# A change to a kernel

A Trainium2 kernel in raw Bass. Each change is traced through the code before it is run; then its result is given, and at the end why.

## The inputs

From the reference program:

~~~python
kernel_name = 'mk_adj_preln_d4_adj_r2_0ffb12'
~~~

The reference program's inputs, by name, type and shape:

~~~text
x: float32 [8, 2048, 128]
adj: float32 [2048, 2048]
L0_gnn_W: float32 [128, 128]
L1_gnn_W: float32 [128, 128]
L1_gnn_a: float32 [256, 1]
L2_gnn_Wg0: float32 [128, 128]
L2_gnn_bg0: float32 [128]
L2_gnn_Wg1: float32 [128, 128]
L2_gnn_bg1: float32 [128]
L2_gnn_Wih: float32 [4, 512, 128]
L2_gnn_Whh: float32 [4, 512, 128]
L2_gnn_bih: float32 [4, 512]
L2_gnn_bhh: float32 [4, 512]
L3_gnn_W1: float32 [256, 128]
L3_gnn_b1: float32 [256]
L3_gnn_g1: float32 [256]
L3_gnn_be1: float32 [256]
L3_gnn_W2: float32 [128, 256]
L3_gnn_b2: float32 [128]
L3_gnn_g2: float32 [128]
L3_gnn_be2: float32 [128]
~~~

## The kernel

This version passes the check below. Parts that the changes do not touch are left out, as marked.

~~~python
import concourse.bass as bass
from concourse import mybir
from contextlib import ExitStack
F32 = mybir.dt.float32
F32R = mybir.dt.float32r
U8 = mybir.dt.uint8
I32 = mybir.dt.int32
ALU = mybir.AluOpType
ACT = mybir.ActivationFunctionType
AX = mybir.AxisListType
P = 128
B, N, D = 8, 2048, 128
T = N // P
W = B * D
EPS = 1e-5
ALPHA = 0.2
# ... lines 17 to 19 left out
SPREAD = 40.0
CH = 4
CW = N // CH
RING = 4
class Tile:
    def __init__(self, off, i=None):
        self.off, self.i = off, i
    @property
    def n(self):
        return self.off if self.i is None else self.i * 2 + self.off
    @property
    def pair(self):
        return self.off // 2 if self.i is None else self.i + self.off // 2
    @property
    def par(self):
        return self.off % 2
    def __add__(self, k):
        return Tile(self.off + k, self.i)
    def __sub__(self, k):
        return Tile(self.off - k, self.i)
    def within(self, lo, hi):
        return self.i is not None or lo <= self.off < hi
# ... lines 42 to 49 left out
class Chain:
    def __init__(self, eng, sem, links):
        self.eng, self.sem, self.links = eng, sem, links
    def step(self, t):
        self.base, self.k = t * self.links, 0
    def link(self, ins):
        self.k += 1
        assert self.k <= self.links
        ins.then_inc(self.sem, 1)
        self.eng.wait_ge(self.sem, self.base + self.k)
def over(col, width):
    return col.unsqueeze(2).to_broadcast([col.shape[0], col.shape[1], width])
class Program:
    def __init__(self, nc, ctx):
        self.nc, self.ctx, self.live = nc, ctx, []
    def sem(self, name):
        self.live.append(self.nc.alloc_semaphore(name))
        return self.live[-1]
# ... lines 68 to 70 left out
            def _(pool):
                for sem in self.live:
                    pool.sem_clear(sem)
        for sem in self.live:
            self.nc.release_semaphore(sem)
        self.live = []
    def sems(self, name, n=2):
        return [self.sem(f"{name}{k}") for k in range(n)]
    def sb(self, ctx, name, shape, dt=F32):
        return ctx.enter_context(self.nc.sbuf_tensor(name, shape, dt))
    def ps(self, ctx, name, shape):
        return ctx.enter_context(self.nc.psum_tensor(name, shape, F32))
# ... lines 83 to 90 left out
        self.scale = prog.sb(ctx, f"{name}_scale", [P, blocks])
        self.shift = prog.sb(ctx, f"{name}_shift", [P, blocks])
        self.half = prog.sb(ctx, f"{name}_half", [P, blocks])
        self.own = prog.sem(f"{name}_own")
# ... lines 95 to 98 left out
    def vector(self, dve, t, x, later, part=None):
        lo, hi = part or (0, self.blocks)
        for b in range(lo, hi):
            last = dve.bn_stats(self.six[:, b], x[:, b])
        if hi < self.blocks:
            return
        chain = Chain(dve, self.own, 2)
        chain.step(t)
        chain.link(last)
        dve.memset(self.carrier[:, :], 0.0)
        for b in range(self.blocks):
            last = dve.bn_aggr(self.mv[:, b], self.six[:, b])
        chain.link(last)
        if later:
            dve.wait_ge(self.scaled, t)
        dve.tensor_scalar(self.minus_mean[:, :], self.mv[:, :, 0], -1.0, None, ALU.mult)
        dve.tensor_scalar(self.var_eps[:, :], self.mv[:, :, 1], EPS, None, ALU.add).then_inc(self.measured, 1)
# ... lines 116 to 126 left out
    def scalar(self, act, t, x, out, done, part=None):
        lo, hi = part or (0, self.blocks)
        if lo == 0:
            act.wait_ge(self.scaled, t + 1)
        for b in range(lo, hi):
            last = act.activation(out[:, b], x[:, b], ACT.Relu, bias=self.shift[:, b:b + 1],
                                  scale=self.scale[:, b:b + 1])
        if hi == self.blocks:
            last.then_inc(done, 1)
UPPER = [sum(T - k for k in range(t)) * P for t in range(T + 1)]
def degrees(prog, io, keep, up_d, lo_d, x_tiles, a_col, wc_t):
    nc = prog.nc
    XR = 3
    with ExitStack() as ctx:
# ... lines 141 to 147 left out
        scale = prog.sb(ctx, "d_scale", [P, T * B])
# ... lines 149 to 157 left out
        sem = lambda s: prog.sem(f"d_{s}")
# ... lines 159 to 161 left out
        measured, powered, own = sem("measured"), sem("powered"), sem("own")
# ... lines 163 to 165 left out
        GW = GT * B
        ident, ones = keep["ident"], keep["ones"]
        cut = lambda t: slice(UPPER[t], UPPER[t + 1])
        block = ctx.enter_context(nc.Block())
        @block.sync
        def _(sp):
            sp.dma_start(acol[:, :], a_col).then_inc(wa_in, 16)
            sp.dma_start(wct[:, :], wc_t).then_inc(wa_in, 16)
            for t in range(T):
                sp.dma_start(up[:, cut(t)], up_d[:, cut(t)]).then_inc(a_in[t], 16)
                sp.dma_start(lo[:, cut(t)], lo_d[:, cut(t)]).then_inc(a_in[t], 16)
                if t >= XR:
                    sp.wait_ge(stats_own, t - XR + 1)
                sp.dma_start(xt[:, t % XR], x_tiles[t]).then_inc(x_in[t % XR], 16)
        @block.gpsimd
        def _(pool):
            pool.memset(ident[:, :], 0.0).then_inc(set_up, 1)
            pool.memset(ones[:, :], 1.0).then_inc(set_up, 1)
            pool.wait_ge(set_up, 2)
            pool.affine_select(out=ident[:, :], in_=ident[:, :], compare_op=ALU.not_equal, fill=1.0,
                               base=0, pattern=[[-1, P]], channel_multiplier=1).then_inc(set_up, 1)
            pool.memset(keep["halves"][:, :], -0.5).then_inc(set_up, 1)
            pool.memset(half[:, :], -0.5).then_inc(set_up, 1)
            pool.wait_ge(set_up, 5)
            for g in range(GROUPS):
                pool.wait_ge(measured, g + 1)
                pool.tensor_tensor(scale[:, g * GW:(g + 1) * GW], var[:, g * GW:(g + 1) * GW],
                                   half[:, g * GW:(g + 1) * GW], ALU.pow).then_inc(powered, 1)
            pool.wait_ge(own, 4)
            pool.tensor_tensor(keep["dinv"][:, :], small[:, 1], keep["halves"][:, :], ALU.pow).then_inc(powered, 1)
        @block.scalar
        def _(act):
            for t in range(T):
                act.wait_ge(added, t + 1)
                act.activation(lo[:, cut(t)], up[:, cut(t)], ACT.Relu,
                               accum_out=sym[:, t:t + 1]).then_inc(relued, 1)
# ... lines 202 to 251 left out
        def _(pe):
            pe.wait_ge(wa_wide, 2)
            for k in range(2):
                pe.matmul(pw[:, k], wide_a[:, k], wct[:, :], start=True, stop=True).then_inc(wa_summed, 1)
            for t in range(T - 1):
                pe.wait_ge(relued, t + 1)
                for u in range(t + 1, T):
                    at = UPPER[t] + (u - t) * P
                    last = pe.matmul(pc[:, u:u + 1], lo[:, at:at + P], ones[:, 0:1], start=(t == 0 and u == 1),
                                     stop=(t == u - 1), skip_group_check=True)
            last.then_inc(columned, 1)
def laplacian(prog, io, keep, x_tiles, w_d):
    nc = prog.nc
    R = 3
    PIECES = CH * T
    with ExitStack() as ctx:
# ... lines 268 to 277 left out
        wsb = prog.sb(ctx, "l0_w", [P, D])
# ... lines 279 to 282 left out
        acc = prog.ps(ctx, "l0_acc", [P, B, CW])
        ident = keep["ident"]
        sem, sems = (lambda s: prog.sem(f"l0_{s}")), (lambda s, n: prog.sems(f"l0_{s}", n))
        raw_in, x_in, w_in = sems("raw_in", R), sems("x_in", 2), sem("w_in")
# ... lines 287 to 290 left out
        used, summed, copied, projected = sem("used"), sem("summed"), sems("copied", 2), sem("projected")
        relued, x_done, h_done, scored = sem("relued"), sem("x_done"), sem("h_done"), sem("scored")
        x_out, h_out = sems("x_out", CH), sem("h_out")
        own, deg_own, rs_turned, rs_copied, rs_out = sem("own"), sem("deg_own"), sem("rs_turned"), sem("rs_copied"), sem("rs_out")
        block = ctx.enter_context(nc.Block())
# ... lines 296 to 310 left out
        FINISH, ADD, NORMALISE, SCORE = 1, (2, 5, 8, 11), (3, 6, 9, 12), (4, 7, 10, 13)
# ... lines 312 to 423 left out
        def _(pool):
            ln.pool_setup(pool)
            for own_ln in ln_end:
                own_ln.pool_setup(pool)
            for t in range(T - CH):
                ln.pool(pool, t, h_done, t > 0)
            for own_ln in ln_end:
                own_ln.pool(pool, 0, h_done, False)
            pool.wait_ge(own, 3)
            pool.tensor_tensor(keep["dinv3"][:, :], keep["deg3"][:, :], keep["halves"][:, :], ALU.pow)
        @block.vector
        def _(dve):
            wa_own = Chain(dve, sem("wa_own"), 3)
            def add(gp):
# ... lines 438 to 446 left out
                if diagonal(gp):
                    at = s % CH * P
# ... lines 449 to 567 left out
def spread(prog, io, keep, name, jobs):
# ... lines 569 to 579 left out
    with ExitStack() as ctx:
# ... lines 581 to 589 left out
        row = prog.sb(ctx, n_("row"), [P, N])
        wsb = [prog.sb(ctx, n_(f"w{k}"), [P, j["w"].shape[1]]) for k, j in enumerate(jobs)]
# ... lines 592 to 594 left out
        acc = prog.ps(ctx, n_("acc"), [P, B, CW])
        ident = keep["ident"]
        sem, sems = (lambda s: prog.sem(n_(s))), (lambda s, n: prog.sems(n_(s), n))
        raw_in, h_in, w_in, row_in = sems("raw_in", RING), sems("h_in", 2), sem("w_in"), sem("row_in")
        fixed, a_high, a_low, used = sem("fixed"), sem("a_high"), sem("a_low"), sem("used")
# ... lines 600 to 603 left out
        block = ctx.enter_context(nc.Block())
# ... lines 605 to 622 left out
        def _(sp):
# ... lines 624 to 636 left out
            def weights():
# ... lines 638 to 678 left out
        def _(act):
# ... lines 680 to 686 left out
            def features(h):
# ... lines 688 to 692 left out
                act.activation(g_hi[:, h % T], hraw[:, h % 2], ACT.Relu if kind == "L2b" else ACT.Copy,
                               scale=sc).then_inc(g_high, 1)
# ... lines 695 to 719 left out
        def _(dve):
            def fix(gp):
                if gp < TOTAL and diagonal(gp):
                    at = gp % CH * P
# ... lines 724 to 789 left out
        def _(pe):
            def chunk(ch):
                n, c = chunks[ch]
                for s in range(T):
# ... lines 794 to 808 left out
                    if s < T - 1:
                        last.then_inc(used, 1)
            def project(ch):
                n, c = chunks[ch]
                kind = jobs[n]["kind"]
                for r in range(UNITS[kind]):
# ... lines 815 to 824 left out
                    else:
# ... lines 826 to 829 left out
                        last = pe.matmul(acc[:, b], wsb[n][:, k * P:(k + 1) * P], ut[:, b], start=True, stop=True)
                    last.then_inc(projected, 1)
            if deep:
                pe.transpose(acc[0:T, 0, 0:P], keep["dinv3"][:, :], ident[:, :]).then_inc(d_turned, 1)
            for ch in range(len(chunks)):
                chunk(ch)
                if ch == 0:
                    pe.wait_ge(w_in, w_loads)
                project(ch)
def attention(prog, io, keep, weights):
    nc = prog.nc
    with ExitStack() as ctx:
        mT = prog.sb(ctx, "c_mT", [P, T, N], U8)
        wsb = prog.sb(ctx, "c_w", [P, D])
        bounds = prog.sb(ctx, "c_bounds", [P, 3, B])
# ... lines 845 to 947 stand in the diff
    with ExitStack() as ctx:
        hb = prog.sb(ctx, "n_hb", [P, 2, T, D + 1])
        row = prog.sb(ctx, "n_row", [P, 2, N])
# ... lines 951 to 961 stand in the diff
        ident = keep["ident"]
        sem, sems = (lambda s: prog.sem(f"n_{s}")), (lambda s: prog.sems(f"n_{s}"))
# ... lines 964 to 993 stand in the diff
                    if b.within(2, B + 1):
                        store(b - 2)
                    if b.within(1, B + 1):
                        if b.within(2, B + 1):
                            sp.wait_ge(x_out, b.n * 16 - 16)
                        sp.dma_start(xt[:, :, :], batch_view(io["x1"])[b.n - 1]).then_inc(x_in, 16)
                batches(sp, slot)
                store(Tile(B - 1))
                sp.wait_ge(x_out, 16 * B)
# ... lines 1003 to 1019 stand in the diff
                    ln.scalar(act, b.n, xt[:, :, :], hn[:, :, :], h_done, blocks)
# ... lines 1021 to 1027 stand in the diff
                                   scale=cols[:, b.par, 2, j:j + 1]).then_inc(raised, 1)
                def slot(b):
# ... lines 1030 to 1035 stand in the diff
                            normalise(b - 1, NORMALISE[j])
# ... lines 1037 to 1042 stand in the diff
                        dve.wait_ge(raised, b.n * T - T)
                    dve.tensor_scalar(cols[:, b.par], factors[:, :, b.n, :], 1.0, None, ALU.mult)\
                       .then_inc(cols_set, 1)
                def mask(b, j):
# ... lines 1047 to 1053 stand in the diff
                    dve.scalar_tensor_tensor(pr[:, j % DEPTH].rearrange("p (c i) -> p c i", i=P),
                                             e[:, j % DEPTH].rearrange("p (c i) -> p c i", i=P),
# ... lines 1056 to 1073 stand in the diff
                    dve.wait_ge(projected, b.n * QUARTERS + q + 1)
                    xq = xt[:, QT * q:QT * q + QT]
                    dve.tensor_tensor(xq, pq[:, 1, :].rearrange("p (c j) -> p c j", j=D), xq, ALU.add)\
                       .then_inc(x_done, 1)
                columns(Tile(0))
                def slot(b):
# ... lines 1080 to 1085 stand in the diff
                            q = ADD.index(j)
                            add(b - 1, q)
                            dve.wait_ge(x_done, b.n * QUARTERS - QUARTERS + q + 1)
                            ln.vector(dve, b.n - 1, xt[:, :, :], b.within(2, B + 1), (QT * q, QT * q + QT))
                        if b.within(0, B - 1) and j == COLUMNS:
                            columns(b + 1)
# ... lines 1092 to 1100 stand in the diff
                    pe.wait_ge(masked, b.n * T + j + 1)
# ... lines 1102 to 1117 stand in the diff
                    if q or b.within(1, B):
                        pe.wait_ge(x_done, b.n * QUARTERS + q)
                    for c in range(QT):
                        last = pe.matmul(pq[:, 1, c * D:(c + 1) * D], ut[:, c], wsb[:, :], start=True, stop=True)
                    last.then_inc(projected, 1)
                def slot(b):
                    for j in range(T):
                        if b.within(0, B):
                            accumulate(b, j)
                        if b.within(1, B + 1) and j in TURN:
                            turn(b - 1, TURN.index(j))
                        if b.within(1, B + 1) and j in PROJECT:
                            project(b - 1, PROJECT.index(j))
                batches(pe, slot)
def attention_wide(prog, io, keep, shared):
    nc = prog.nc
    BANK = 3
    NBANK = -(-T // BANK)
    QUARTERS, QT = 4, T // 4
    TURN, PROJECT, COPY, ADD = ([k + 2 * q for q in range(QUARTERS)] for k in (2, 3, 4, 5))
    MEASURE, NORMALISE, MAXIMA, TURN_ROWS, COPY_ROWS = 12, {13: (0, 6), 14: (6, 11), 15: (11, 16)}, 8, 10, 11
    batch_view = lambda d: d.rearrange("t p b f -> b p t f")
    mT, wsb, bounds = shared["mT"], shared["wsb"], shared["bounds"]
    with ExitStack() as ctx:
        mrow = prog.sb(ctx, "c_mrow", [P, T, N], U8)
        hb = prog.sb(ctx, "c_hb", [P, 2, T, D + 1])
        s2row = prog.sb(ctx, "c_s2row", [P, N])
# ... lines 1145 to 1157 left out
        rec = prog.sb(ctx, "c_rec", [P, NBANK * BANK])
        acc = prog.ps(ctx, "c_acc", [P, NBANK, 512])
        pq = prog.ps(ctx, "c_pq", [P, 2, 512])
        ln = LayerNorm(prog, ctx, "cln", T)
        ident = keep["ident"]
        sem, sems = (lambda s: prog.sem(f"c_{s}")), (lambda s: prog.sems(f"c_{s}"))
        ones_set, mrow_set, adj_in = sem("ones_set"), sem("mrow_set"), sems("adj_in")
        h_in, row_in = sems("h_in"), sem("row_in")
        max_own, maxed = sem("max_own"), sem("maxed")
        r_turned, r_copied, r_out, r_in = sem("r_turned"), sem("r_copied"), sem("r_out"), sems("r_in")
        z_ready, exped, masked, used = sem("z_ready"), sem("exped"), sem("masked"), sem("used")
        rec_own, normed = sem("rec_own"), sem("normed")
        u_turned, ut_ready, projected = sem("u_turned"), sem("ut_ready"), sem("projected")
        x_in, x_done, x_out = sem("x_in"), sem("x_done"), sem("x_out")
        h_done, h_out = sem("h_done"), sem("h_out")
        block = ctx.enter_context(nc.Block())
# ... lines 1174 to 1176 left out
        def _(sp):
            with sp.If(wide_flag(sp, shared) == 1):
                def inputs(b):
                    if b.within(1, B):
                        sp.wait_ge(maxed, b.n * (T + 1))
                    sp.dma_start(s2row[:, :], io["s2row"].rearrange("(b t) j -> b (t j)", b=B)[b.n]
                                 .partition_broadcast(P)).then_inc(row_in, 16)
                    if b.within(2, B):
                        sp.wait_ge(used, b.n * T - T)
                    sp.dma_start(hb[:, b.par, :, 0:D], batch_view(io["h1"])[b.n]).then_inc(h_in[b.par], 16)
# ... lines 1187 to 1217 left out
        def _(pool):
            with pool.If(wide_flag(pool, shared) == 1):
                ln.pool_setup(pool)
                pool.memset(hb[:, :, :, D:D + 1], 1.0).then_inc(ones_set, 1)
                run_slots(pool, lambda b: ln.pool(pool, b.n, h_done, b.within(1, B)), B, 2, 2)
        @block.scalar
        def _(act):
            with act.If(wide_flag(act, shared) == 1):
# ... lines 1226 to 1230 left out
                def copy_rows(b):
                    act.wait_ge(r_turned, b.n + 1)
                    act.activation(rT[:, :], pq[0:2 * T, 0, 0:P], ACT.Copy).then_inc(r_copied, 1)
                def copy_turned(b, q):
                    act.wait_ge(u_turned, b.n * QUARTERS + q + 1)
                    act.activation(ut[:, :, :], pq[:, 0, :].rearrange("p (c j) -> p c j", j=P),
                                   ACT.Copy).then_inc(ut_ready, 1)
# ... lines 1238 to 1242 left out
                def slot(b):
                    for j in range(T):
                        if b.within(0, B):
# ... lines 1246 to 1248 left out
                            act.activation(e[:, j % 2], z[:, j % 2], ACT.Exp,
                                           bias=cols[:, b.par, 0, j:j + 1]).then_inc(exped, 1)
# ... lines 1251 to 1258 left out
        def _(dve):
            with dve.If(wide_flag(dve, shared) == 1):
                def maxima(b):
                    m, tmp, carrier = (mtmp[:, k] for k in range(3))
                    s1, s2 = keep["s1"][:, b.n, :], keep["s2"][:, b.n, :]
# ... lines 1264 to 1272 left out
                    dve.tensor_scalar(s2row[:, :], s2row[:, :], low[:, 0:1], None,
                                      ALU.subtract).then_inc(maxed, 1)
                    for t in range(T):
                        dve.wait_ge(maxed, b.n * (T + 1) + t + 1)
                        dve.memset(carrier[:, t:t + 1], 0.0)
                        dve.tensor_tensor_reduce(rows[:, b.par, t % 2], s2row[:, :], mrow[:, t], 1.0, 0.0,
                                                 ALU.mult, ALU.max, m[:, t:t + 1]).then_inc(maxed, 1)
                    dve.wait_ge(maxed, (b.n + 1) * (T + 1))
                    own.link(dve.scalar_tensor_tensor(tmp, m, low[:, 0:1], s1, ALU.add, ALU.add))
                    own.link(dve.scalar_tensor_tensor(m, tmp, ALPHA, tmp, ALU.mult, ALU.max))
                    dve.tensor_tensor(rcol[:, 0], s1, m, ALU.subtract)
                    own.link(dve.tensor_scalar(tmp, s1, ALPHA, None, ALU.mult))
                    own.link(dve.tensor_tensor(rcol[:, 1], tmp, m, ALU.subtract))
                def exponents(b, j):
                    if j == 0:
                        dve.wait_ge(r_in[b.par], b.pair * 32 + 32)
                    if j >= 2 or b.within(1, B):
                        dve.wait_ge(exped, b.n * T + j - 1)
                    dve.scalar_tensor_tensor(z[:, j % 2], rows[:, b.par, 1], cols[:, b.par, 1, j:j + 1],
# ... lines 1292 to 1298 stand in the diff
                    dve.tensor_tensor(pr[:, j % 2].rearrange("p (c i) -> p c i", i=P),
                                      e[:, j % 2].rearrange("p (c i) -> p c i", i=P),
                                      mT[:, j].rearrange("p (c i) -> p c i", i=P),
                                      ALU.mult).then_inc(masked, 1)
                def divide(b):
                    own = Chain(dve, rec_own, NBANK)
                    own.step(b.n)
                    dve.wait_ge(used, b.n * T + T)
                    for k in range(NBANK):
                        n = min(BANK, T - k * BANK)
                        a3 = acc[:, k, 0:n * (D + 1)].rearrange("p (c j) -> p c j", j=D + 1)
                        own.link(dve.reciprocal(rec[:, k * BANK:k * BANK + n], a3[:, :, D]))
                        dve.tensor_tensor(u[:, k * BANK:k * BANK + n], a3[:, :, 0:D],
                                          over(rec[:, k * BANK:k * BANK + n], D), ALU.mult).then_inc(normed, 1)
                def add(b, q):
                    if q == 0:
                        dve.wait_ge(x_in, b.n * 16 + 16)
                    dve.wait_ge(projected, b.n * QUARTERS + q + 1)
# ... lines 1317 to 1324 left out
                def slot(b):
                    for j in range(T):
# ... lines 1327 to 1338 left out
                        if b.within(1, B + 1) and j == MEASURE:
                            dve.wait_ge(x_done, b.n * QUARTERS)
# ... lines 1341 to 1345 left out
        def _(pe):
            with pe.If(wide_flag(pe, shared) == 1):
                pe.wait_ge(shared["w_in"], 16)
                pe.wait_ge(ones_set, 1)
                def turn_rows(b):
                    pe.wait_ge(max_own, b.n * 5 + 5)
                    pe.transpose(pq[0:2 * T, 0, 0:P], rcol[:, :, :].rearrange("p k t -> p (k t)"),
                                 ident[:, :]).then_inc(r_turned, 1)
                def accumulate(b, j):
                    if j == 0:
                        pe.wait_ge(h_in[b.par], b.pair * 16 + 16)
                        if b.within(1, B):
                            pe.wait_ge(normed, b.n * NBANK)
# ... lines 1359 to 1364 left out
                    last.then_inc(used, 1)
                def turn(b, q):
                    if q == 0:
                        pe.wait_ge(normed, (b.n + 1) * NBANK)
# ... lines 1369 to 1409 left out
    block = lambda s: RESIDUE_AT[s] * 512
# ... lines 1411 to 1431 left out
def recurrences(prog, io, keep, weights):
# ... lines 1433 to 1437 left out
    before = [sum(len(g) for g in gates[:k]) for k in range(NU + 1)]
    NG = before[NU]
    with ExitStack() as ctx:
# ... lines 1441 to 1444 left out
        pair = range(2)
# ... lines 1446 to 1460 left out
        ps = [prog.ps(ctx, f"r_ps{k}", [P, 4, 512]) for k in pair]
        ident = keep["ident"]
        ln = LayerNorm(prog, ctx, "rln", T)
        sem, sems = (lambda s: prog.sem(f"r_{s}")), (lambda s: prog.sems(f"r_{s}"))
        w_in, b_in, w_high, w_split = sem("w_in"), sem("b_in"), sem("w_high"), sem("w_split")
        b_ready = sem("b_ready")
        h_in, raw_high, raw_split = sems("h_in"), sems("raw_high"), sems("raw_split")
        summed, activated = sems("summed"), sems("activated")
        own, cell_ready, squashed = sems("own"), sems("cell_ready"), sems("squashed")
# ... lines 1470 to 1473 left out
        batch_view = lambda d: d.rearrange("t p b f -> b p t f")
# ... lines 1475 to 1477 left out
            def _(sp):
                for k, name in enumerate(("wih", "whh")):
                    sp.dma_start(hx[k][:, :].rearrange("p (l g) -> p l g", g=G4), weights[name]).then_inc(w_in, 16)
                for k, name in enumerate(("bih", "bhh")):
                    sp.dma_start(bias[:, k], weights[name]).then_inc(b_in, 16)
                for k in pair:
                    sp.dma_start(raw[k][:, :], io["hT"][k]).then_inc(h_in[k], 16)
            @block.scalar
            def _(act):
                act.wait_ge(w_in, 32)
                for k in range(2):
                    act.activation(w_hi[:, k].rearrange("p l g -> p (l g)"), hx[k][:, :], ACT.Copy).then_inc(w_high, 1)
                for k in pair:
                    act.wait_ge(h_in[k], 16)
                    act.activation(raw_hi[k][:, :], raw[k][:, :], ACT.Copy).then_inc(raw_high[k], 1)
            @block.vector
            def _(dve):
                dve.wait_ge(b_in, 32)
                dve.tensor_tensor(bias[:, 2], bias[:, 0], bias[:, 1], ALU.add).then_inc(b_ready, 1)
                for k in range(2):
                    dve.wait_ge(w_high, k + 1)
                    dve.tensor_tensor(w_lo[:, k].rearrange("p l g -> p (l g)"), hx[k][:, :],
                                      w_hi[:, k].rearrange("p l g -> p (l g)").bitcast(F32),
                                      ALU.subtract).then_inc(w_split, 1)
                for k in pair:
                    dve.wait_ge(raw_high[k], 1)
                    dve.tensor_tensor(raw_lo[k][:, :], raw[k][:, :], raw_hi[k][:, :].bitcast(F32),
                                      ALU.subtract).then_inc(raw_split[k], 1)
        block = ctx.enter_context(nc.Block())
# ... lines 1507 to 1512 left out
        NORMALISE = {**{5 + n: (0, part) for n, part in enumerate(PARTS)},
# ... lines 1514 to 1623 left out
        def _(dve):
            def update(i, n, k):
# ... lines 1626 to 1628 left out
                at = i * NG + before[n]
# ... lines 1630 to 1756 left out
        sem, sems = (lambda s: prog.sem(f"m_{s}")), (lambda s: prog.sems(f"m_{s}"))
        w_in, v_in, powered, aff_own = (sem(s) for s in ("w_in", "v_in", "powered", "aff_own"))
# ... lines 1759 to 1762 left out
        ident = keep["ident"]
        block = ctx.enter_context(nc.Block())
# ... lines 1765 to 1794 left out
        def _(pool):
            half = keep["halves"]
            for j in range(3):
                pool.wait_ge(aff_own, 6 * j + 2)
                pool.tensor_tensor(var[:, j:j + 1], var[:, j:j + 1], half[:, 0:1], ALU.pow).then_inc(powered, 1)
# ... lines 1800 to 1865 left out
        prog = Program(nc, ctx)
        io = {"rows": rows, "pieces": adjT}
# ... lines 1868 to 1870 left out
        io["mT"] = nc.dram_tensor("mT", [T, P, N], U8).ap()
# ... lines 1872 to 1874 left out
        io["s2row"] = nc.dram_tensor("s2row", [B * T, P], F32).ap()
        io["erow"] = nc.dram_tensor("erow", [B * T, P], F32).ap()
        io["rrow"] = nc.dram_tensor("rrow", [2 * T, P], F32).ap()
        keep = {k: prog.sb(ctx, f"k_{k}", s) for k, s in dict(
            ident=[P, P], ones=[P, 2], halves=[P, T], rs=[P, T], rsT=[P, P], dinv=[P, T], nhd=[P, T], dia=[P, T], ndeg2=[P, T],
            gscale=[P, T, B], gshift=[P, T, B],
            deg3=[P, T], dinv3=[P, T], wa=[P, 2, D], s1=[P, B, T], s2=[P, B, T], bn1=[P, 2, 2 * T, 6]).items()}
# ... lines 1882 to 1888 left out
        recurrences(prog, io, keep, dict(wih=wih, whh=whh, bih=bih, bhh=bhh))
        spread(prog, io, keep, "l3", [dict(kind="L3", h=io["h3"], w=w1)])
        perceptron(prog, io, keep, dict(w2=w2, vec=vec), out)
# ... lines 1892 to 1934 left out
~~~

## The check

Each version is built for the chip and then run in the instruction-level simulator with its race detector on. The run must end, and the outputs must be finite and agree with the reference within bounds. A version can fail by a data race, a semaphore race, a deadlock, NaN or inf, wrong values, a read of memory that it has not written, or a refusal by the build. The simulator fills memory that was never written with NaN and refuses most reads of bytes that still belong to an earlier tile.

## Change 1, to the kernel above

~~~diff
--- before.py
+++ after.py
@@ -845,103 +845,114 @@
         is_wide = prog.sb(ctx, "c_is_wide", [P, 1], I32)
         factors = prog.sb(ctx, "c_factors", [P, 3, B, T])
         w_in, mT_in = prog.sem("c_w_in"), prog.sem("c_mT_in")
-        shared = dict(mT=mT, wsb=wsb, bounds=bounds, is_wide=is_wide, factors=factors, mT_in=mT_in, w_in=w_in)
-        attention_ranges(prog, io, keep, weights, shared)
+        shared = dict(mT=mT, wsb=wsb, bounds=bounds, is_wide=is_wide, factors=factors, mT_in=mT_in, w_in=w_in,
+                      weights=weights)
         attention_near(prog, io, keep, shared)
         attention_wide(prog, io, keep, shared)
-def attention_ranges(prog, io, keep, weights, shared):
-    nc = prog.nc
+def attention_ranges(prog, ctx, io, keep, shared, acc, row):
     bounds, factors = shared["bounds"], shared["factors"]
-    with ExitStack() as ctx:
-        ends = prog.sb(ctx, "g_ends", [P, 2, B])
-        ends_T = prog.sb(ctx, "g_ends_T", [2 * B, 1])
-        apart = prog.sb(ctx, "g_apart", [2 * B, 2 * B])
-        ones = prog.sb(ctx, "g_ones", [2 * B, P])
-        s2T = prog.sb(ctx, "g_s2T", [P, P])
-        dist = prog.sb(ctx, "g_dist", [P, 2, B, T])
-        erow = prog.sb(ctx, "g_erow", [P, 2, B, T])
-        wide = prog.sb(ctx, "g_wide", [P, 1])
-        ps = prog.ps(ctx, "g_ps", [P, 3, 512])
-        names = ("s2_turned", "s2_copied", "ends_own", "ends_turned", "ones_set", "spread", "known", "drawn",
-                 "e_ready", "e_turned", "e_copied", "stored")
-        s = {k: prog.sem(f"g_{k}") for k in names}
-        s1, s2 = keep["s1"], keep["s2"]
-        ident = keep["ident"]
-        block = ctx.enter_context(nc.Block())
-        @block.sync
-        def _(sp):
-            sp.dma_start(shared["wsb"][:, :], weights).then_inc(shared["w_in"], 16)
-            sp.wait_ge(s["s2_copied"], 1)
-            sp.dma_start(io["s2row"], s2T[:, :]).then_inc(s["stored"], 16)
-            sp.wait_ge(s["e_copied"], 1)
-            sp.dma_start(io["erow"], erow[:, 1].rearrange("p b t -> p (b t)")).then_inc(s["stored"], 16)
-            sp.wait_ge(s["stored"], 32)
-        @block.gpsimd
-        def _(pool):
-            pool.memset(ones[:, :], 1.0).then_inc(s["ones_set"], 1)
-        @block.scalar
-        def _(act):
-            for t in range(T):
-                act.dma_start(shared["mT"][:, t], io["mT"][t]).then_inc(shared["mT_in"], 16)
-            act.wait_ge(s["s2_turned"], 1)
-            act.activation(s2T[:, :], ps[:, 0, 0:P], ACT.Copy).then_inc(s["s2_copied"], 1)
-            act.wait_ge(s["drawn"], 3)
-            act.activation(erow[:, 0], dist[:, 0], ACT.Exp).then_inc(s["e_ready"], 1)
-            act.activation(factors[:, 0], dist[:, 1], ACT.Exp).then_inc(s["e_ready"], 1)
-            act.activation(factors[:, 2], dist[:, 1], ACT.Exp, scale=ALPHA)
-            act.wait_ge(s["e_turned"], 1)
-            act.activation(erow[:, 1].rearrange("p b t -> p (b t)"), ps[:, 0, 0:P],
-                           ACT.Copy).then_inc(s["e_copied"], 1)
-        @block.tensor
-        def _(pe):
-            pe.transpose(ps[:, 0, 0:P], s2[:, :, :].rearrange("p b t -> p (b t)"),
-                         ident[:, :]).then_inc(s["s2_turned"], 1)
-            pe.wait_ge(s["ends_own"], 3)
-            pe.transpose(ps[0:2 * B, 1, 0:P], ends[:, :, :].rearrange("p k b -> p (k b)"),
-                         ident[:, :]).then_inc(s["ends_turned"], 1)
-            pe.wait_ge(s["ones_set"], 1)
-            pe.wait_ge(s["ends_own"], 5)
-            pe.matmul(ps[:, 2, 0:2 * B], ones[:, :], apart[:, :], start=True, stop=True).then_inc(s["spread"], 1)
-            pe.wait_ge(s["e_ready"], 1)
-            pe.wait_ge(s["s2_copied"], 1)
-            pe.transpose(ps[:, 0, 0:P], erow[:, 0].rearrange("p b t -> p (b t)"),
-                         ident[:, :]).then_inc(s["e_turned"], 1)
-        @block.vector
-        def _(dve):
-            own = s["ends_own"]
-            dve.tensor_reduce(ends[:, 0], s2[:, :, :], AX.X, ALU.max).then_inc(own, 1)
-            dve.tensor_reduce(ends[:, 1], s2[:, :, :], AX.X, ALU.min).then_inc(own, 1)
-            dve.wait_ge(own, 2)
-            dve.tensor_scalar(ends[:, 1], ends[:, 1], -1.0, None, ALU.mult).then_inc(own, 1)
-            dve.wait_ge(s["ends_turned"], 1)
-            dve.tensor_reduce(ends_T[:, :], ps[0:2 * B, 1, 0:P], AX.X, ALU.max).then_inc(own, 1)
-            dve.wait_ge(own, 4)
-            dve.tensor_scalar(apart[:, :], ident[0:2 * B, 0:2 * B], ends_T[:, 0:1], None, ALU.mult).then_inc(own, 1)
-            dve.wait_ge(s["spread"], 1)
-            dve.tensor_scalar(bounds[:, 0], ps[:, 2, 0:B], 1.0, None, ALU.mult).then_inc(s["known"], 1)
-            dve.tensor_scalar(bounds[:, 1], ps[:, 2, B:2 * B], -1.0, None, ALU.mult).then_inc(s["known"], 1)
-            dve.wait_ge(s["known"], 2)
-            dve.tensor_tensor(dist[:, 0], s1[:, :, :], over(bounds[:, 0], T), ALU.add).then_inc(s["drawn"], 1)
-            dve.tensor_tensor(dist[:, 1], s2[:, :, :], over(bounds[:, 0], T), ALU.subtract).then_inc(s["drawn"], 1)
-            dve.wait_ge(s["drawn"], 2)
-            dve.tensor_scalar(dist[:, 0], dist[:, 0], 0.0, ALPHA - 1.0, ALU.max, ALU.mult).then_inc(s["drawn"], 1)
-            dve.tensor_tensor(bounds[:, 2], bounds[:, 0], bounds[:, 1], ALU.subtract).then_inc(s["known"], 1)
-            dve.wait_ge(s["known"], 3)
-            dve.tensor_reduce(wide[:, :], bounds[:, 2], AX.X, ALU.max).then_inc(s["known"], 1)
-            dve.wait_ge(s["known"], 4)
-            dve.tensor_scalar(shared["is_wide"][:, :], wide[:, :], SPREAD, None, ALU.is_gt)
-            dve.wait_ge(s["e_ready"], 2)
-            dve.tensor_scalar(factors[:, 1], factors[:, 0], -1.0, None, ALU.mult)
+    ends = prog.sb(ctx, "g_ends", [P, 2, B])
+    ends_T = prog.sb(ctx, "g_ends_T", [2 * B, 1])
+    apart = prog.sb(ctx, "g_apart", [2 * B, 2 * B])
+    ones = prog.sb(ctx, "g_ones", [2 * B, P])
+    s2T = prog.sb(ctx, "g_s2T", [P, P])
+    dist = prog.sb(ctx, "g_dist", [P, 2, B, T])
+    erow = prog.sb(ctx, "g_erow", [P, 2, B, T])
+    wide = prog.sb(ctx, "g_wide", [P, 1])
+    ps = acc
+    select = prog.sb(ctx, "g_select", [P, T, P])
+    names = ("s2_turned", "s2_copied", "ends_own", "ends_turned", "ones_set", "spread", "known", "drawn",
+             "e_ready", "e_turned", "e_copied", "stored", "flagged",
+             "selected", "row_spread", "row_ready")
+    s = {k: prog.sem(f"g_{k}") for k in names}
+    s1, s2 = keep["s1"], keep["s2"]
+    ident = keep["ident"]
+    def sync(sp):
+        sp.dma_start(shared["mT"][:, :, :], io["mT"].rearrange("t p n -> p t n")).then_inc(shared["mT_in"], 16)
+        sp.dma_start(shared["wsb"][:, :], shared["weights"]).then_inc(shared["w_in"], 16)
+        sp.wait_ge(s["s2_copied"], 1)
+        sp.dma_start(io["s2row"], s2T[:, :]).then_inc(s["stored"], 16)
+        sp.wait_ge(s["e_copied"], 1)
+        sp.dma_start(io["erow"], erow[:, 1].rearrange("p b t -> p (b t)")).then_inc(s["stored"], 16)
+        sp.wait_ge(s["stored"], 32)
+    def gpsimd(pool):
+        pool.memset(ones[:, :], 1.0).then_inc(s["ones_set"], 1)
+    def scalar(act):
+        act.wait_ge(s["s2_turned"], 1)
+        act.activation(s2T[:, :], ps[:, 0, 0:P], ACT.Copy).then_inc(s["s2_copied"], 1)
+        act.wait_ge(s["drawn"], 3)
+        act.activation(erow[:, 0], dist[:, 0], ACT.Exp).then_inc(s["e_ready"], 1)
+        act.activation(factors[:, 0], dist[:, 1], ACT.Exp).then_inc(s["e_ready"], 1)
+        act.activation(factors[:, 2], dist[:, 1], ACT.Exp, scale=ALPHA).then_inc(s["e_ready"], 1)
+        act.wait_ge(s["e_turned"], 1)
+        act.activation(erow[:, 1].rearrange("p b t -> p (b t)"), ps[:, 0, 0:P],
+                       ACT.Copy).then_inc(s["e_copied"], 1)
+        act.wait_ge(s["row_spread"], 1)
+        act.activation(row[:, 0, 0:N // 2].rearrange("p (a n) -> p a n", n=512), acc[:, 2:4], ACT.Copy)\
+           .then_inc(s["row_ready"], 1)
+    def tensor(pe):
+        pe.transpose(ps[:, 0, 0:P], s2[:, :, :].rearrange("p b t -> p (b t)"),
+                     ident[:, :]).then_inc(s["s2_turned"], 1)
+        pe.wait_ge(s["ends_own"], 3)
+        pe.transpose(ps[0:2 * B, 1, 0:P], ends[:, :, :].rearrange("p k b -> p (k b)"),
+                     ident[:, :]).then_inc(s["ends_turned"], 1)
+        pe.wait_ge(s["ones_set"], 1)
+        pe.wait_ge(s["ends_own"], 5)
+        pe.matmul(ps[:, 2, 0:2 * B], ones[:, :], apart[:, :], start=True, stop=True).then_inc(s["spread"], 1)
+        pe.wait_ge(s["e_ready"], 1)
+        pe.wait_ge(s["s2_copied"], 1)
+        pe.transpose(ps[:, 0, 0:P], erow[:, 0].rearrange("p b t -> p (b t)"),
+                     ident[:, :]).then_inc(s["e_turned"], 1)
+        pe.wait_ge(s["selected"], 1)
+        pe.wait_ge(s["e_copied"], 1)
+        for t in range(T):
+            last = pe.matmul(acc[:, 2 + t // 4, t % 4 * P:(t % 4 + 1) * P], select[:, t],
+                             erow[:, 1].rearrange("p b t -> p (b t)"), start=True, stop=True)
+            if t == T // 2 - 1:
+                last.then_inc(s["row_spread"], 1)
+        last.then_inc(s["row_spread"], 1)
+    def vector(dve):
+        own = s["ends_own"]
+        dve.tensor_reduce(ends[:, 0], s2[:, :, :], AX.X, ALU.max).then_inc(own, 1)
+        dve.tensor_reduce(ends[:, 1], s2[:, :, :], AX.X, ALU.min).then_inc(own, 1)
+        dve.wait_ge(own, 2)
+        dve.tensor_scalar(ends[:, 1], ends[:, 1], -1.0, None, ALU.mult).then_inc(own, 1)
+        dve.wait_ge(s["ends_turned"], 1)
+        dve.tensor_reduce(ends_T[:, :], ps[0:2 * B, 1, 0:P], AX.X, ALU.max).then_inc(own, 1)
+        dve.wait_ge(own, 4)
+        dve.tensor_scalar(apart[:, :], ident[0:2 * B, 0:2 * B], ends_T[:, 0:1], None, ALU.mult).then_inc(own, 1)
+        dve.wait_ge(s["spread"], 1)
+        dve.tensor_scalar(bounds[:, 0], ps[:, 2, 0:B], 1.0, None, ALU.mult).then_inc(s["known"], 1)
+        dve.tensor_scalar(bounds[:, 1], ps[:, 2, B:2 * B], -1.0, None, ALU.mult).then_inc(s["known"], 1)
+        dve.wait_ge(s["known"], 2)
+        dve.tensor_tensor(dist[:, 0], s1[:, :, :], over(bounds[:, 0], T), ALU.add).then_inc(s["drawn"], 1)
+        dve.tensor_tensor(dist[:, 1], s2[:, :, :], over(bounds[:, 0], T), ALU.subtract).then_inc(s["drawn"], 1)
+        dve.wait_ge(s["drawn"], 2)
+        dve.tensor_scalar(dist[:, 0], dist[:, 0], 0.0, ALPHA - 1.0, ALU.max, ALU.mult).then_inc(s["drawn"], 1)
+        dve.tensor_tensor(bounds[:, 2], bounds[:, 0], bounds[:, 1], ALU.subtract).then_inc(s["known"], 1)
+        dve.wait_ge(s["known"], 3)
+        dve.tensor_reduce(wide[:, :], bounds[:, 2], AX.X, ALU.max).then_inc(s["known"], 1)
+        dve.wait_ge(s["known"], 4)
+        dve.tensor_scalar(shared["is_wide"][:, :], wide[:, :], SPREAD, None, ALU.is_gt).then_inc(s["flagged"], 1)
+        dve.tensor_copy(select[:, :, :], ident[:, 0:T].unsqueeze(2).to_broadcast([P, T, P])).then_inc(s["selected"], 1)
+        dve.wait_ge(s["e_ready"], 3)
+        dve.tensor_scalar(factors[:, 1], factors[:, 0], -1.0, None, ALU.mult).then_inc(own, 1)
+        dve.wait_ge(own, 6)
+        dve.wait_ge(s["row_spread"], 2)
+        dve.tensor_copy(row[:, 0, N // 2:N].rearrange("p (a n) -> p a n", n=512), acc[:, 4:6])\
+           .then_inc(s["row_ready"], 1)
+    return s, dict(sync=sync, gpsimd=gpsimd, scalar=scalar, vector=vector, tensor=tensor)
 def wide_flag(eng, shared):
     return eng.value_load(shared["is_wide"][0:1, 0:1], min_val=0, max_val=1)
 def attention_near(prog, io, keep, shared):
     nc = prog.nc
     BANK = 3
     NBANK = -(-T // BANK)
+    HALF_BANKS = NBANK // 2
     DEPTH = 4
     QUARTERS, QT = 4, T // 4
-    TURN, PROJECT, ADD, COPY = ([k + 2 * q for q in range(QUARTERS)] for k in (1, 2, 4, 4))
-    DIVIDE, COLUMNS = 2, 8
+    TURN, PROJECT, ADD, COPY = ([k + 2 * q for q in range(QUARTERS)] for k in (2, 3, 5, 4))
+    TAKE, DIVIDE, COLUMNS = 0, 2, 8
     NORMALISE = {13: (0, 6), 14: (6, 11), 15: (11, 16)}
     batch_view = lambda d: d.rearrange("t p b f -> b p t f")
     mT, factors, wsb = shared["mT"], shared["factors"], shared["wsb"]
@@ -951,11 +962,12 @@
         cols = prog.sb(ctx, "n_cols", [P, 2, 3, T])
         e = prog.sb(ctx, "n_e", [P, DEPTH, N])
         pr = prog.sb(ctx, "n_p", [P, DEPTH, N])
-        u = prog.sb(ctx, "n_u", [P, T, D])
+        u = prog.sb(ctx, "n_u", [P, NBANK, BANK * (D + 1)])
         ut = prog.sb(ctx, "n_ut", [P, QT, P])
         xt = prog.sb(ctx, "n_xt", [P, T, D])
         hn = prog.sb(ctx, "n_hn", [P, T, D])
         rec = prog.sb(ctx, "n_rec", [P, NBANK * BANK])
+        u_of = lambda t: u[:, t // BANK, t % BANK * (D + 1):t % BANK * (D + 1) + D]
         acc = prog.ps(ctx, "n_acc", [P, NBANK, 512])
         pq = prog.ps(ctx, "n_pq", [P, 2, 512])
         ln = LayerNorm(prog, ctx, "nln", T)
@@ -964,30 +976,36 @@
         ones_set, cols_set = sem("ones_set"), sem("cols_set")
         h_in, r_in = sems("h_in"), sems("r_in")
         raised, masked, used = sem("raised"), sem("masked"), sem("used")
-        rec_own, normed = sem("rec_own"), sem("normed")
+        rec_own, normed, taken = sem("rec_own"), sem("normed"), sems("taken")
         u_turned, ut_ready, projected = sem("u_turned"), sem("ut_ready"), sem("projected")
         x_in, x_done, x_out = sem("x_in"), sem("x_done"), sem("x_out")
         h_done, h_out = sem("h_done"), sem("h_out")
+        g, ranges = attention_ranges(prog, ctx, io, keep, shared, acc, row)
         block = ctx.enter_context(nc.Block())
         def batches(eng, slot):
             run_slots(eng, slot, B + 1, 2, 3)
         @block.sync
         def _(sp):
+            sp.dma_start(hb[:, 0, :, 0:D], batch_view(io["h1"])[0]).then_inc(h_in[0], 16)
+            ranges["sync"](sp)
+            sp.wait_ge(h_in[0], 16)
+            sp.wait_ge(g["flagged"], 1)
             with sp.If(wide_flag(sp, shared) == 0):
                 def inputs(b):
                     if b.within(2, B):
                         sp.wait_ge(raised, b.n * T - T)
-                    sp.dma_start(row[:, b.par], io["erow"].rearrange("(b t) j -> b (t j)", b=B)[b.n]
-                                 .partition_broadcast(P)).then_inc(r_in[b.par], 16)
+                    if b.within(1, B):
+                        sp.dma_start(row[:, b.par], io["erow"].rearrange("(b t) j -> b (t j)", b=B)[b.n]
+                                     .partition_broadcast(P)).then_inc(r_in[b.par], 16)
                     if b.within(2, B):
                         sp.wait_ge(used, b.n * T - T)
-                    sp.dma_start(hb[:, b.par, :, 0:D], batch_view(io["h1"])[b.n]).then_inc(h_in[b.par], 16)
+                    if b.within(1, B):
+                        sp.dma_start(hb[:, b.par, :, 0:D], batch_view(io["h1"])[b.n]).then_inc(h_in[b.par], 16)
                 def store(b):
                     sp.wait_ge(x_done, b.n * QUARTERS + QUARTERS)
                     sp.dma_start(batch_view(io["x2"])[b.n], xt[:, :, :]).then_inc(x_out, 16)
                     sp.wait_ge(h_done, b.n + 1)
                     sp.dma_start(batch_view(io["h2"])[b.n], hn[:, :, :]).then_inc(h_out, 16)
-                inputs(Tile(0))
                 def slot(b):
                     if b.within(0, B - 1):
                         inputs(b + 1)
@@ -1003,17 +1021,28 @@
                 sp.wait_ge(h_out, 16 * B)
         @block.gpsimd
         def _(pool):
+            ranges["gpsimd"](pool)
+            pool.wait_ge(g["flagged"], 1)
             with pool.If(wide_flag(pool, shared) == 0):
                 ln.pool_setup(pool)
                 pool.memset(hb[:, :, :, D:D + 1], 1.0).then_inc(ones_set, 1)
                 run_slots(pool, lambda b: ln.pool(pool, b.n, h_done, b.within(1, B)), B, 2, 2)
         @block.scalar
         def _(act):
+            ranges["scalar"](act)
+            act.wait_ge(g["flagged"], 1)
             with act.If(wide_flag(act, shared) == 0):
                 def copy_turned(b, q):
                     act.wait_ge(u_turned, b.n * QUARTERS + q + 1)
                     act.activation(ut[:, :, :], pq[:, 0, :].rearrange("p (c j) -> p c j", j=P),
                                    ACT.Copy).then_inc(ut_ready, 1)
+                def take(b):
+                    act.wait_ge(used, b.n * T + T)
+                    if b.within(1, B):
+                        act.wait_ge(u_turned, b.n * QUARTERS)
+                    for k in range(1, NBANK, 2):
+                        n = min(BANK, T - k * BANK) * (D + 1)
+                        act.activation(u[:, k, 0:n], acc[:, k, 0:n], ACT.Copy).then_inc(taken[1], 1)
                 def normalise(b, blocks):
                     if blocks[0] == 0 and b.within(1, B):
                         act.wait_ge(h_out, b.n * 16)
@@ -1021,7 +1050,10 @@
                 def raise_over(b, j):
                     if j == 0:
                         act.wait_ge(cols_set, b.n + 1)
-                        act.wait_ge(r_in[b.par], b.pair * 16 + 16)
+                        if b.within(1, B):
+                            act.wait_ge(r_in[b.par], b.pair * 16 + 16 * b.par)
+                        else:
+                            act.wait_ge(g["row_ready"], 2)
                     if j >= DEPTH or b.within(1, B):
                         act.wait_ge(masked, b.n * T + j - DEPTH + 1)
                     act.activation(e[:, j % DEPTH], row[:, b.par], ACT.Relu, bias=cols[:, b.par, 1, j:j + 1],
@@ -1030,6 +1062,8 @@
                     for j in range(T):
                         if b.within(0, B):
                             raise_over(b, j)
+                        if b.within(1, B + 1) and j == TAKE:
+                            take(b - 1)
                         if b.within(1, B + 1) and j in COPY:
                             copy_turned(b - 1, COPY.index(j))
                         if b.within(1, B + 1) and j in NORMALISE:
@@ -1037,6 +1071,8 @@
                 batches(act, slot)
         @block.vector
         def _(dve):
+            ranges["vector"](dve)
+            dve.wait_ge(g["flagged"], 1)
             with dve.If(wide_flag(dve, shared) == 0):
                 def columns(b):
                     if b.within(2, B):
@@ -1047,7 +1083,7 @@
                     if j == 0:
                         dve.wait_ge(cols_set, b.n + 1)
                         if b.i is None and b.off == 0:
-                            dve.wait_ge(shared["mT_in"], 16 * T)
+                            dve.wait_ge(shared["mT_in"], 16)
                     if j >= DEPTH or b.within(1, B):
                         dve.wait_ge(used, b.n * T + j - DEPTH + 1)
                     dve.wait_ge(raised, b.n * T + j + 1)
@@ -1056,18 +1092,24 @@
                                              cols[:, b.par, 0, j:j + 1],
                                              mT[:, j].rearrange("p (c i) -> p c i", i=P),
                                              ALU.add, ALU.mult).then_inc(masked, 1)
+                def take(b):
+                    dve.wait_ge(used, b.n * T + T)
+                    if b.within(1, B):
+                        dve.wait_ge(u_turned, b.n * QUARTERS)
+                    for k in range(0, NBANK, 2):
+                        n = min(BANK, T - k * BANK) * (D + 1)
+                        dve.tensor_copy(u[:, k, 0:n], acc[:, k, 0:n]).then_inc(taken[0], 1)
                 def divide(b):
-                    own = Chain(dve, rec_own, NBANK)
+                    own = Chain(dve, rec_own, 1)
                     own.step(b.n)
-                    dve.wait_ge(used, b.n * T + T)
-                    for k in range(NBANK):
-                        n = min(BANK, T - k * BANK)
-                        if k == 0 and b.within(1, B):
-                            dve.wait_ge(u_turned, b.n * QUARTERS)
-                        a3 = acc[:, k, 0:n * (D + 1)].rearrange("p (c j) -> p c j", j=D + 1)
-                        own.link(dve.reciprocal(rec[:, k * BANK:k * BANK + n], a3[:, :, D]))
-                        dve.tensor_tensor(u[:, k * BANK:k * BANK + n], a3[:, :, 0:D],
-                                          over(rec[:, k * BANK:k * BANK + n], D), ALU.mult).then_inc(normed, 1)
+                    for k in range(2):
+                        dve.wait_ge(taken[k], b.n * HALF_BANKS + HALF_BANKS)
+                    u4 = u[:, :, :].rearrange("p k (c j) -> p (k c) j", j=D + 1)
+                    own.link(dve.reciprocal(rec[:, 0:T], u4[:, 0:T, D]))
+                    for q in range(QUARTERS):
+                        at = slice(QT * q, QT * q + QT)
+                        dve.tensor_tensor(u4[:, at, 0:D], u4[:, at, 0:D], over(rec[:, at], D),
+                                          ALU.mult).then_inc(normed, 1)
                 def add(b, q):
                     if q == 0:
                         dve.wait_ge(x_in, b.n * 16 + 16)
@@ -1080,6 +1122,8 @@
                     for j in range(T):
                         if b.within(0, B):
                             mask(b, j)
+                        if b.within(1, B + 1) and j == TAKE:
+                            take(b - 1)
                         if b.within(1, B + 1) and j == DIVIDE:
                             divide(b - 1)
                         if b.within(1, B + 1) and j in ADD:
@@ -1092,9 +1136,12 @@
                 batches(dve, slot)
         @block.tensor
         def _(pe):
+            ranges["tensor"](pe)
+            pe.wait_ge(g["flagged"], 1)
             with pe.If(wide_flag(pe, shared) == 0):
                 pe.wait_ge(shared["w_in"], 16)
                 pe.wait_ge(ones_set, 1)
+                pe.wait_ge(g["row_ready"], 2)
                 def accumulate(b, j):
                     if j == 0:
                         pe.wait_ge(h_in[b.par], b.pair * 16 + 16)
@@ -1102,16 +1149,15 @@
                     for t in range(T):
                         k, o = t // BANK, (t % BANK) * (D + 1)
                         if j == 0 and o == 0 and b.within(1, B):
-                            pe.wait_ge(normed, (b.n - 1) * NBANK + k + 1)
+                            pe.wait_ge(taken[k % 2], (b.n - 1) * HALF_BANKS + k // 2 + 1)
                         last = pe.matmul(acc[:, k, o:o + D + 1], pr[:, j % DEPTH, t * P:(t + 1) * P],
                                          hb[:, b.par, j], start=(j == 0 and o == 0), stop=(j == T - 1),
                                          skip_group_check=True)
                     last.then_inc(used, 1)
                 def turn(b, q):
-                    if q == 0:
-                        pe.wait_ge(normed, (b.n + 1) * NBANK)
+                    pe.wait_ge(normed, b.n * QUARTERS + q + 1)
                     for c in range(QT):
-                        last = pe.transpose(pq[:, 0, c * P:(c + 1) * P], u[:, QT * q + c], ident[:, :])
+                        last = pe.transpose(pq[:, 0, c * P:(c + 1) * P], u_of(QT * q + c), ident[:, :])
                     last.then_inc(u_turned, 1)
                 def project(b, q):
                     pe.wait_ge(ut_ready, b.n * QUARTERS + q + 1)
@@ -1292,7 +1338,7 @@
                                              rows[:, b.par, 0], ALU.add, ALU.max).then_inc(z_ready, 1)
                 def mask(b, j):
                     if j == 0 and b.off == 0 and b.i is None:
-                        dve.wait_ge(shared["mT_in"], 16 * T)
+                        dve.wait_ge(shared["mT_in"], 16)
                     dve.wait_ge(exped, b.n * T + j + 1)
                     if j >= 2 or b.within(1, B):
                         dve.wait_ge(used, b.n * T + j - 1)
~~~

### Trace

1. The diff, in order:
- `attention`: `shared` gains `weights`; the separate ranges phase goes.
- `attention_ranges`: its PSUM becomes `acc`; adds `g_select` [P,16,128] and the semaphores `flagged`, `selected`, `row_spread`, `row_ready`; returns engine functions. `mT` arrives in one DMA on sync. `row[:, 0]` for batch 0 is built by 16 matmuls into banks 2 to 5.
- `attention_near`: new `TURN`, `PROJECT`, `ADD`, `TAKE`, `HALF_BANKS`; `u` becomes [P,6,387].
- Sync: batch 0's `hb` load is hoisted, its `row` load dropped. Every engine waits `flagged`.
- Scalar and vector: `take` copies odd and even banks; `divide` works in place in `u`.
- Tensor: waits on `row_ready`, `taken`, and `normed` per quarter.
- Both `mT_in` waits become 16.

2. Space. PSUM stays 6 + 2 = 8 banks. SBUF in near: `mT` 32768, `e` and `pr` 65536, `hb` 16512, `row` 16384, `xt` and `hn` 16384, `u` 9288, `ut` 2048, the `g_` tensors about 11400, the others above about 2.6K, `keep` about 6K, plus a small LayerNorm. That is near 180 KB, against about 212992 usable bytes.

3. Does the lost block end leave `is_wide` or `factors` unordered? `is_wide` increments `flagged`, and all five engines wait `flagged` 1 before `value_load`. `factors[:, 0]` and `[:, 2]` lie behind `e_ready` 3. `factors[:, 1]` is the sixth increment of `own` (2 reduces, negate, `ends_T`, `apart`, then this), and `wait_ge(own, 6)` precedes `columns(Tile(0))`. Ordered.

4. PSUM reuse within ranges. Bank 0: the second transpose waits `s2_copied`, and its read ends at `e_copied`, for which tensor waits. Bank 1: `ends_T` is complete at `ends_own` 4, and tensor waits 5. Bank 2: the `bounds` reads are covered by `known` 2, which vector awaits before issuing `select`; tensor waits `selected`. At t=7 `row_spread` reaches 1 with banks 2 and 3 complete; scalar reads `acc[:, 2:4]` while tensor writes 4 and 5. At t=15 it reaches 2 and vector reads 4 and 5. The Trainium skill's PSUM page forbids two engines on one bank and quadrant at once; these pairs use different banks. `row_ready` 2 needs both readers, and tensor awaits it before `accumulate`.

5. Values of batch 0's row. `select[k, t, m] = ident[k, t]`, so the product is `erow[t, 1, n]` on every output partition. After the transpose, partition b*16+t holds tile t of batch b, so t = 0..15 is batch 0. Output columns: t=0 to row 0..127, t=7 to 896..1023, t=8 (bank 4) to 1024, t=15 to 1920..2047. This equals the former DRAM broadcast. `erow[:, 0]` is exp of a non-positive number, so the zeros of `select` meet no infinity. `start=True` on each matmul clears only bits, and none of these groups accumulates further.

6. Do the `row` waits of later batches hold? `r_in[0]` now counts batches 2, 4, 6; `r_in[1]` counts 1, 3, 5, 7. The wait is `pair*16 + 16*par`: b=1 gives 16, b=2 gives 16, b=3 gives 32, b=6 gives 48, b=7 gives 64. Each matches. The batch 2 load into `row[:, 0]` waits `raised` 16, and scalar's reads followed `row_ready` 2. `erow` in DRAM is complete, since sync waited `stored` 32.

7. `hb[:, 0]`: the hoisted DMA raises `h_in[0]` to 16, sync waits for it even in the wide case, and tensor waits 16. Batch 2 gives 32, matching `pair*16+16`. The gpsimd memset touches column D only.

8. `mT`: one DMA with 2048-byte runs, 16 rows per partition, increments 16 once. Both consumers wait 16. Its issue does not depend on the flag, so the wide path is fed too. Descriptor counts per engine are far below 65,535.

9. `take`. Vector takes k = 0, 2, 4 and scalar k = 1, 3, 5: three increments each per batch, which is `HALF_BANKS`. Tensor at b=1: k=0 needs `taken[0]` 1, k=1 needs `taken[1]` 1, k=5 (t=15, o=0) needs `taken[1]` 3. At b=7 k=5 needs 21. Both engines first wait `used` b*16+16, so all 16 accumulations have landed. Tensor writes bank k only after that bank's copy. Overwriting `u` for b waits `u_turned` 4b, all turns of b-1; those imply `normed`, hence the earlier reciprocal and multiplies are complete.

10. `divide`. It waits both `taken` at 3b+3. `u4` views 18 blocks of 129; block t is bank t//3, offset t%3, agreeing with `u_of`. Bank 5 gets 129 elements, only block 15; blocks 16 and 17 are unwritten, but 0:16 is read. The skill's Vector page warns that a same-engine read-after-write needs a semaphore: `own.link` waits b+1 after the reciprocal before `rec` is read. The multiply is elementwise in place with the same pattern.

11. Turns. `normed` counts 4 per batch, and turn(b,q) waits 4b+q+1. PSUM `pq[:, 0]`: project q waits `ut_ready` q+1 and stands before turn q+1 on tensor (slots 3 then 4), so scalar's read is over. `ut`: copy q+1 waits `u_turned` q+2, whose transpose follows project q; that page states matmuls complete in program order.

12. Deadlock in slot b? Vector runs mask(b,0), then take(b-1), needing `used` 16b and, from b=2 on, `u_turned` 4(b-1). Scalar does raise_over(b,0) then take; tensor waits masked(b,0), then `taken`. At j=2 tensor's turn waits `normed` from vector's j=2 divide, after mask(b,2), which needs no fresh `used`. At j=3 project waits scalar's copy at j=4, behind raise_over(b,4), which needs mask(b,0) only. At j=5 project q=1 waits `x_done` from vector's add at j=5; mask(b,5) needs `used` 16b+2, already met. Add q=3 at 11 precedes normalise at 13. Slot 8 runs the tail for batch 7 with no new accumulation. No cycle appears.

13. In ranges, scalar blocks on `row_spread` only after `e_copied`, and vector issues `selected` before its `e_ready` 3 wait. That chain closes also. `run_slots` itself is among the left-out lines; the printed `within` guards suit its peeled ends.

14. The riskiest new access is tensor's accumulation into banks the ranges code and two takers read; `pe.wait_ge(g["row_ready"], 2)` and the `taken[k % 2]` wait close it. No fault was found, so the forecast is that this version meets the check.

Verdict before the run: it passes the check (chance of passing: 87 in 100).

### Result

The version passed the check. It also gave the right result on a Trainium2 chip.

## Why change 1 passed

A near version failed with a data race:

~~~text
RaceCondition: Single-core race (core 0)
READ(c_factors) without proper synchronization with prior op WRITE(c_factors) which is DVE instruction #1096, but this READ is only synchronized with DVE instructions through #1095.
Prior Instruction I-6114 : DVE TensorScalarPtr wait:S[g_e_ready]>=2 out=[dt.float32@c_factors_set+128:[[384, 128], [1, 128]]] in=[dt.float32@c_factors_set:[[384, 128], [1, 128]], -1] op0=AluOpType.mult reverse0=False op1=AluOpType.bypass reverse1=False apply_transpose=False is_tensor_scalar_addr=False is_scalar_tensor_tensor=False is_tensor_tensor_scan=False negate_second_output=False 
[cut]
~~~

From that version to this one:

~~~diff
--- before.py
+++ after.py
@@ -884,5 +884,5 @@
         act.activation(erow[:, 0], dist[:, 0], ACT.Exp).then_inc(s["e_ready"], 1)
         act.activation(factors[:, 0], dist[:, 1], ACT.Exp).then_inc(s["e_ready"], 1)
-        act.activation(factors[:, 2], dist[:, 1], ACT.Exp, scale=ALPHA)
+        act.activation(factors[:, 2], dist[:, 1], ACT.Exp, scale=ALPHA).then_inc(s["e_ready"], 1)
         act.wait_ge(s["e_turned"], 1)
         act.activation(erow[:, 1].rearrange("p b t -> p (b t)"), ps[:, 0, 0:P],
@@ -936,6 +936,7 @@
         dve.tensor_scalar(shared["is_wide"][:, :], wide[:, :], SPREAD, None, ALU.is_gt).then_inc(s["flagged"], 1)
         dve.tensor_copy(select[:, :, :], ident[:, 0:T].unsqueeze(2).to_broadcast([P, T, P])).then_inc(s["selected"], 1)
-        dve.wait_ge(s["e_ready"], 2)
-        dve.tensor_scalar(factors[:, 1], factors[:, 0], -1.0, None, ALU.mult)
+        dve.wait_ge(s["e_ready"], 3)
+        dve.tensor_scalar(factors[:, 1], factors[:, 0], -1.0, None, ALU.mult).then_inc(own, 1)
+        dve.wait_ge(own, 6)
         dve.wait_ge(s["row_spread"], 2)
         dve.tensor_copy(row[:, 0, N // 2:N].rearrange("p (a n) -> p a n", n=512), acc[:, 4:6])\
@@ -988,4 +989,5 @@
             sp.dma_start(hb[:, 0, :, 0:D], batch_view(io["h1"])[0]).then_inc(h_in[0], 16)
             ranges["sync"](sp)
+            sp.wait_ge(h_in[0], 16)
             sp.wait_ge(g["flagged"], 1)
             with sp.If(wide_flag(sp, shared) == 0):
~~~

The riskiest effect of the merge is that the ranges code no longer ends in its own block. In the old kernel `factors[:, 1]` and `factors[:, 2]` also carried no increment. They were likely protected there by the block boundary before the near code.

Now `columns(Tile(0))` reads batch 0 of all three planes of `factors` in the same vector stream, and `flagged` cannot cover that read, because it is raised before `factors[:, 1]` is written. What orders it is `.then_inc(own, 1)` as the sixth increment (two reduces, negate, `ends_T`, `apart`, this one), followed by `dve.wait_ge(own, 6)`. `e_ready` at 3 covers scalar's `factors[:, 2]`.

The near version lacked these. Its message names the write at offset 128 of `c_factors`, I-6114, which waits `g_e_ready` >= 2 and is DVE #1096. The read was synchronized only through #1095. The reader is cut off, but is likely the `cols` instruction in `columns`.

The deciding rule, which the message applies and the Trainium skill's VectorE page supports: within one block, a read after a write on the same engine needs a wait or an explicit drain between them. That page also measured that one intervening DVE op removes the stale read. The `row` copy stands between here, so harm on a chip from the near version is unproven (not run). The `h_in[0]` wait answers a separate matter that this message does not show.

The trace in hindsight. Step 3 decided it: it asked what the lost block end left open, and recounted `own` to 6 and `e_ready` to 3 before `columns(Tile(0))`. That is exactly the place where the near version raced.

Step 11 has one false attribution: "that page states matmuls complete in program order". The last page it follows is the Vector page; the PSUM and TensorE pages state this. The ordering itself holds.

The other counts recompute correctly, among them `taken[1]` 21, `r_in[1]` 64 and 11400 bytes for the `g_` tensors. Step 13 leaned on the left-out `run_slots`; the pass settles that for this run. Step 14 named the `acc` banks as riskiest, while the near run points to `factors`.

To carry over. When two blocks are merged into one, list every last write that had no increment and was read in the later block, including reads on the writing engine, and check that a wait that covers that write, or on the writing engine an explicit drain, stands before the read.
